# Rework of the masked-Gram logit kernel's group schedule, its tail path and its weight masking

A Trainium2 kernel in raw Bass, reviewed for correctness before it was run.

## The reference

~~~python
import numpy as np
import jax
import jax.numpy as jnp
def _softmax(x, axis=-1):
    return jax.nn.softmax(x, axis=axis)
def _gelu(x):
    return jax.nn.gelu(x, approximate=True)
def _silu(x):
    return jax.nn.silu(x)
def _sigmoid(x):
    return jax.nn.sigmoid(x)
def _layernorm(x, axis=-1, eps=1e-05):
    m = jnp.mean(x, axis=axis, keepdims=True)
    v = jnp.var(x, axis=axis, keepdims=True)
    return (x - m) / jnp.sqrt(v + eps)
def _scatter_add(tgt, idx, src, axis=0):
    return tgt.at[idx].add(src)
def _segment_sum(src, seg, n):
    return jax.ops.segment_sum(src, seg, n)
kernel_name = 'mk_rec_standalone_d1_rec_r8_2f0dd0'
def setup_inputs(seed: int=0):
    np.random.seed(seed)
    _w = jnp.asarray
    def _rec_inputs():
        import jax
        import jax.numpy as jnp
        _rk = jax.random.key(seed)
        r_x = -0.00011082 + 0.999858 * jax.random.normal(jax.random.fold_in(_rk, 1), (2048, 40, 128), jnp.float32)
        return r_x
    r_x = _rec_inputs()
    def _L0_rec_setup():
        import jax, jax.numpy as jnp
        import numpy as np
        key = jax.random.key(seed)
        k1, k2 = jax.random.split(key)
        B, F, D = (1024, 40, 128)
        x = jax.random.normal(k1, (B, F, D), dtype=jnp.float32)
        W = jax.random.normal(k2, (F, F), dtype=jnp.float32)
        return {'x': x, 'W': W}
    _L0_rec_all = _L0_rec_setup()
    _L0_rec_in = {k: v for k, v in _L0_rec_all.items() if k in ('W',)}
    del _L0_rec_all
    return {'r_x': r_x, 'L0_rec_W': _L0_rec_in['W']}
def reference(r_x, L0_rec_W):
    import jax
    import jax.numpy as jnp
    def _L0_rec_ref(x, W):
        import jax, jax.numpy as jnp
        import numpy as np
        F = x.shape[1]
        mask = jnp.triu(jnp.ones((F, F), dtype=x.dtype), k=1)
        gram = jnp.einsum('bfd,bgd->bfg', x, x)
        logit = jnp.einsum('bfg,fg->b', gram, W * mask)
        return logit[:, None]
    y = _L0_rec_ref(r_x, L0_rec_W)
    return y
_drawn_inputs = setup_inputs
def setup_inputs(seed=0):
    import zlib
    import numpy as np
    out = dict(_drawn_inputs(seed))
    spreads = {}
    factors = {}
    for name, (base, spread) in spreads.items():
        noise = np.random.default_rng([zlib.crc32(name.encode()), seed]).standard_normal(out[name].shape)
        drawn = base * np.exp(spread * noise) if base else spread * noise
        out[name] = jnp.asarray(drawn.astype(out[name].dtype))
    for name, factor in factors.items():
        out[name] = (out[name] * factor).astype(out[name].dtype)
    return out
~~~

## The kernel before

This version passed the check below.

~~~python
import concourse.bass as bass
from concourse import mybir
from contextlib import ExitStack
def masked_gram_logit_kernel(nc: bass.Bass, x: bass.AP, w: bass.AP, out: bass.AP):
    fp32 = mybir.dt.float32
    ALU = mybir.AluOpType
    ACT = mybir.ActivationFunctionType
    AX = mybir.AxisListType
    B, F, D = x.shape
    K = 128 // F
    LANES = K * F
    TRIPLES = B // K
    REST = B - K * TRIPLES
    BANK = 512
    G = 4 * BANK // D
    RING = 6
    PRODS = 3
    GROUPS = TRIPLES // G
    ROUNDS = GROUPS // RING
    TAIL = TRIPLES - GROUPS * G
    TAILW = TAIL + (1 if REST else 0)
    ON_ACT = 10
    PIECE = BANK // D
    HEAD = [(a, a + PIECE) for a in range(0, G, PIECE)]
    ENDS = [(a, min(a + PIECE, TAILW)) for a in range(0, TAILW, PIECE)]
    WARM = 2
    LAST_ON_ACT = 1
    SUMS = TRIPLES + (1 if REST else 0)
    ROWS = 112
    PER = GROUPS * G // ROWS
    assert GROUPS == ROUNDS * RING and REST and ROUNDS > 1 and GROUPS * G == ROWS * PER
    x_triples = x[0:K * TRIPLES, :, :].rearrange("(t k) f d -> (k f) t d", k=K)
    x_rest = x[K * TRIPLES:B, :, :].rearrange("b f d -> (b f) d")
    ctx = ExitStack()
    with ctx:
        def sb(name, shape):
            return ctx.enter_context(nc.sbuf_tensor(name, shape, fp32))
        def sem(name):
            return ctx.enter_context(nc.semaphore(name))
        weights = sb("weights", [LANES, LANES])
        x_ring = sb("x_ring", [LANES, RING, G, D])
        x_tail = sb("x_tail", [LANES, TAILW, D])
        products = sb("products", [LANES, PRODS, G, D])
        lane_sums = sb("lane_sums", [LANES, SUMS])
        zeros = sb("zeros", [LANES, BANK])
        batch_ones = sb("batch_ones", [LANES, K])
        logits = sb("logits", [ROWS, PER * K])
        end_logits = sb("end_logits", [TAILW, K])
        y = ctx.enter_context(nc.psum_tensor("y", [LANES, 2, G, D], fp32))
        totals = y[0:ROWS, 1, 0, 0:PER * K]
        end_totals = y[0:TAILW, 1, PIECE, 0:K]
        zeros_ready = sem("zeros_ready")
        w_loaded = sem("w_loaded")
        weights_ready = sem("weights_ready")
        ones_filled = sem("ones_filled")
        ones_ready = sem("ones_ready")
        blocks_masked = sem("blocks_masked")
        head_loaded = [sem(f"head_loaded_{i}") for i in range(len(HEAD))]
        x_loaded = [sem(f"x_loaded_{s}") for s in range(RING)]
        tail_cleared = sem("tail_cleared")
        tail_loaded = sem("tail_loaded")
        y_ready = sem("y_ready")
        multiplied = sem("multiplied")
        act_summed = sem("act_summed")
        dve_summed = sem("dve_summed")
        end_y_ready = sem("end_y_ready")
        end_multiplied = sem("end_multiplied")
        end_act_summed = sem("end_act_summed")
        end_dve_summed = sem("end_dve_summed")
        totals_ready = sem("totals_ready")
        logits_ready = sem("logits_ready")
        stored = sem("stored")
        block = ctx.enter_context(nc.Block())
        @block.sync
        def _(sp):
            def load(slot, first_triple):
                sp.dma_start(x_ring[:, slot, :, :], x_triples[:, bass.ds(first_triple, G), :])\
                  .then_inc(x_loaded[slot], 16)
            for i, (a, b) in enumerate(HEAD):
                sp.dma_start(x_ring[:, 0, a:b, :], x_triples[:, a:b, :]).then_inc(head_loaded[i], 16)
            for s in range(1, RING):
                load(s, s * G)
            with sp.Fori(1, ROUNDS) as r:
                for s in range(RING):
                    sp.wait_ge(multiplied, (r - 1) * RING + s + 1)
                    load(s, (r * RING + s) * G)
            sp.dma_start(x_tail[:, 0:TAIL, :], x_triples[:, GROUPS * G:TRIPLES, :]).then_inc(tail_loaded, 16)
            sp.wait_ge(tail_cleared, 1)
            sp.dma_start(x_tail[0:REST * F, TAIL, :], x_rest).then_inc(tail_loaded, 16)
            sp.wait_ge(logits_ready, 1)
            sp.dma_start(out[0:ROWS * PER * K, :].rearrange("(p n) o -> p (n o)", n=PER * K), logits[:, :])\
              .then_inc(stored, 16)
            sp.wait_ge(logits_ready, 2)
            sp.dma_start(out[GROUPS * G * K:TRIPLES * K, :].rearrange("(p n) o -> p (n o)", n=K),
                         end_logits[0:TAIL, :]).then_inc(stored, 16)
            sp.wait_ge(stored, 48)
        @block.gpsimd
        def _(pool):
            pool.memset(batch_ones[:, :], 1.0).then_inc(ones_filled, 1)
            pool.wait_ge(w_loaded, 16 * K)
            pool.affine_select(out=weights[:, :], in_=weights[:, :], compare_op=ALU.is_gt, fill=0.0,
                               base=0, pattern=[[1, LANES]], channel_multiplier=-1).then_inc(blocks_masked, 1)
            pool.wait_ge(blocks_masked, 1)
            pool.affine_select(out=weights[:, :], in_=weights[:, :], compare_op=ALU.is_ge, fill=0.0,
                               base=0, pattern=[[-F, K], [0, F]], channel_multiplier=1).then_inc(weights_ready, 1)
            pool.memset(x_tail[:, TAIL, :], 0.0).then_inc(tail_cleared, 1)
            pool.wait_ge(ones_filled, 1)
            pool.affine_select(out=batch_ones[:, :], in_=batch_ones[:, :], compare_op=ALU.is_ge, fill=0.0,
                               base=0, pattern=[[-F, K]], channel_multiplier=1).then_inc(ones_filled, 1)
            pool.wait_ge(ones_filled, 2)
            pool.affine_select(out=batch_ones[:, :], in_=batch_ones[:, :], compare_op=ALU.is_gt, fill=0.0,
                               base=F, pattern=[[F, K]], channel_multiplier=-1).then_inc(ones_ready, 1)
        @block.tensor
        def _(pe):
            def columns(half, moving, a, b):
                return nc.tensor.matmul(y[:, half, a:b, :], weights[:, :], moving[:, a:b, :],
                                        start=True, stop=True)
            def group(s):
                for a, b in HEAD:
                    last = columns(s % 2, x_ring[:, s, :, :], a, b)
                last.then_inc(y_ready, 1)
            pe.wait_ge(zeros_ready, 1)
            for _ in range(WARM):
                nc.tensor.matmul(y[:, 1, 0:PIECE, :], zeros[:, 0:LANES], zeros[:, :], start=True, stop=True)
            pe.wait_ge(weights_ready, 1)
            for i, (a, b) in enumerate(HEAD):
                pe.wait_ge(head_loaded[i], 16)
                last = columns(0, x_ring[:, 0, :, :], a, b)
            last.then_inc(y_ready, 1)
            for s in range(1, RING):
                pe.wait_ge(x_loaded[s], 16)
                if s >= 2:
                    pe.wait_ge(multiplied, s - 1)
                group(s)
            with pe.Fori(1, ROUNDS) as r:
                for s in range(RING):
                    pe.wait_ge(x_loaded[s], r * 16 if s == 0 else (r + 1) * 16)
                    pe.wait_ge(multiplied, r * RING + s - 1)
                    group(s)
            pe.wait_ge(tail_loaded, 32)
            pe.wait_ge(multiplied, GROUPS - 1)
            for a, b in ENDS:
                columns(0, x_tail[:, :, :], a, b).then_inc(end_y_ready, 1)
            pe.wait_ge(ones_ready, 1)
            pe.wait_ge(multiplied, GROUPS)
            pe.wait_ge(act_summed, GROUPS)
            pe.wait_ge(dve_summed, GROUPS)
            by_row = lane_sums[:, 0:GROUPS * G].rearrange("l (p i) -> l i p", i=PER)
            for i in range(PER):
                last = nc.tensor.matmul(totals[:, i * K:(i + 1) * K], by_row[:, i, :], batch_ones[:, :],
                                        start=True, stop=True)
            last.then_inc(totals_ready, 1)
            pe.wait_ge(end_act_summed, len(ENDS))
            pe.wait_ge(end_dve_summed, 1)
            nc.tensor.matmul(end_totals, lane_sums[:, GROUPS * G:SUMS], batch_ones[:, :],
                             start=True, stop=True).then_inc(totals_ready, 1)
        @block.vector
        def _(dve):
            def multiply(half, slot, moving):
                nc.vector.tensor_tensor(products[:, slot, :, :], y[:, half, :, :], moving,
                                        ALU.mult).then_inc(multiplied, 1)
            def sum_share(slot, first_sum):
                nc.vector.tensor_reduce(lane_sums[:, bass.ds(first_sum + ON_ACT, G - ON_ACT)],
                                        products[:, slot, ON_ACT:G, :], AX.X, ALU.add)\
                  .then_inc(dve_summed, 1)
            nc.vector.memset(zeros[:, :], 0.0).then_inc(zeros_ready, 1)
            for s in range(RING):
                dve.wait_ge(y_ready, s + 1)
                if s >= PRODS:
                    dve.wait_ge(act_summed, s - PRODS + 1)
                    dve.wait_ge(dve_summed, s - PRODS + 1)
                multiply(s % 2, s % PRODS, x_ring[:, s, :, :])
                if s >= 1:
                    dve.wait_ge(multiplied, s)
                    sum_share((s - 1) % PRODS, (s - 1) * G)
            with dve.Fori(1, ROUNDS) as r:
                for s in range(RING):
                    dve.wait_ge(y_ready, r * RING + s + 1)
                    dve.wait_ge(act_summed, r * RING + s - PRODS + 1)
                    dve.wait_ge(dve_summed, r * RING + s - PRODS + 1)
                    multiply(s % 2, s % PRODS, x_ring[:, s, :, :])
                    dve.wait_ge(multiplied, r * RING + s)
                    sum_share((s - 1) % PRODS, (r * RING + s - 1) * G)
            dve.wait_ge(act_summed, GROUPS - PRODS + 1)
            dve.wait_ge(dve_summed, GROUPS - PRODS + 1)
            for i, (a, b) in enumerate(ENDS):
                dve.wait_ge(end_y_ready, i + 1)
                nc.vector.tensor_tensor(products[:, GROUPS % PRODS, a:b, :], y[:, 0, a:b, :], x_tail[:, a:b, :],
                                        ALU.mult).then_inc(end_multiplied, 1)
                if i == 0:
                    dve.wait_ge(multiplied, GROUPS)
                    sum_share((GROUPS - 1) % PRODS, (GROUPS - 1) * G)
            dve.wait_ge(end_multiplied, len(ENDS))
            first = ENDS[-1][0] + LAST_ON_ACT
            nc.vector.tensor_reduce(lane_sums[:, GROUPS * G + first:SUMS],
                                    products[:, GROUPS % PRODS, first:TAILW, :], AX.X, ALU.add)\
              .then_inc(end_dve_summed, 1)
            dve.wait_ge(totals_ready, 1)
            nc.vector.tensor_copy(logits[:, :], totals).then_inc(logits_ready, 1)
            dve.wait_ge(totals_ready, 2)
            nc.vector.tensor_copy(end_logits[:, :], end_totals).then_inc(logits_ready, 1)
        @block.scalar
        def _(act):
            for k in range(K):
                act.dma_start(weights[k * F:(k + 1) * F, :].rearrange("g (c f) -> g c f", c=K),
                              w.rearrange("g (c f) -> g c f", c=1).broadcast_to([F, K, F])).then_inc(w_loaded, 16)
            def sum_lanes(slot, first, end, first_sum):
                for j in range(first, end):
                    last = nc.scalar.activation(products[:, slot, j, :], products[:, slot, j, :], ACT.Copy,
                                                accum_out=lane_sums[:, bass.ds(first_sum + j, 1)])
                return last
            for s in range(RING):
                act.wait_ge(multiplied, s + 1)
                sum_lanes(s % PRODS, 0, ON_ACT, s * G).then_inc(act_summed, 1)
            with act.Fori(1, ROUNDS) as r:
                for s in range(RING):
                    act.wait_ge(multiplied, r * RING + s + 1)
                    sum_lanes(s % PRODS, 0, ON_ACT, (r * RING + s) * G).then_inc(act_summed, 1)
            for i, (a, b) in enumerate(ENDS):
                act.wait_ge(end_multiplied, i + 1)
                end = b if i < len(ENDS) - 1 else a + LAST_ON_ACT
                sum_lanes(GROUPS % PRODS, a, end, GROUPS * G).then_inc(end_act_summed, 1)
            act.wait_ge(logits_ready, 2)
            act.dma_start(out[TRIPLES * K:B, :].rearrange("(p n) o -> p (n o)", p=1),
                          end_logits[TAIL:TAILW, 0:REST]).then_inc(stored, 16)
def kernel(**inputs):
    import numpy as _np
    import concourse.bacc as _bacc
    from concourse import mybir as _mybir
    from concourse.bass_utils import run_bass_kernel_spmd as _run
    nc = _bacc.Bacc("TRN2", target_bir_lowering=False, num_devices=1)
    arrays, args = {}, []
    for name in ("r_x", "L0_rec_W"):
        a = _np.ascontiguousarray(inputs[name])
        arrays[f"in_{name}_dram"] = a
        args.append(nc.dram_tensor(f"in_{name}_dram", a.shape, _mybir.dt.from_np(a.dtype), kind="ExternalInput").ap())
    args.append(nc.dram_tensor("out_0_dram", (inputs["r_x"].shape[0], 1), _mybir.dt.float32,
                               kind="ExternalOutput").ap())
    masked_gram_logit_kernel(nc, *args)
    r = _run(nc, [arrays], core_ids=[0])
    return r.results[0]["out_0_dram"]
~~~

## The change

The kernel shortens both ends of its pipeline. The weight blocks now load on the sync queue while GpSimd builds a 0/1 mask, and VectorE forms `weights` with one multiply. The loops are re-based to five unrolled groups plus six trips of six. The last 27 triples become seven bank-sized pieces with their own input and product buffers, spread over both PSUM halves. Each piece is multiplied and summed as it arrives, so the bulk logits need only the first four pieces.

~~~diff
--- before.py
+++ after.py
@@ -12,54 +12,64 @@
     TRIPLES = B // K
     REST = B - K * TRIPLES
     BANK = 512
     G = 4 * BANK // D
+    PIECE = BANK // D
     RING = 6
     PRODS = 3
-    GROUPS = TRIPLES // G
-    ROUNDS = GROUPS // RING
-    TAIL = TRIPLES - GROUPS * G
-    TAILW = TAIL + (1 if REST else 0)
+    FIRST = RING - 1
+    ROUNDS = (TRIPLES // G - FIRST) // RING
+    GROUPS = FIRST + ROUNDS * RING
+    END = TRIPLES - GROUPS * G
+    ENDW = END + 1
+    HEADS = [(a, a + PIECE) for a in range(0, G, PIECE)]
+    ENDS = [(a, min(a + PIECE, ENDW)) for a in range(0, ENDW, PIECE)]
     ON_ACT = 10
-    PIECE = BANK // D
-    HEAD = [(a, a + PIECE) for a in range(0, G, PIECE)]
-    ENDS = [(a, min(a + PIECE, TAILW)) for a in range(0, TAILW, PIECE)]
+    END_ON_ACT = [b - a - 1 for a, b in ENDS[:-1]] + [1]
     WARM = 2
-    LAST_ON_ACT = 1
-    SUMS = TRIPLES + (1 if REST else 0)
+    SUMS = TRIPLES + 1
     ROWS = 112
-    PER = GROUPS * G // ROWS
-    assert GROUPS == ROUNDS * RING and REST and ROUNDS > 1 and GROUPS * G == ROWS * PER
+    PER = SUMS // ROWS
+    BULK = ROWS * PER
+    BULK_ENDS = (BULK - GROUPS * G) // PIECE
+    assert REST and ROUNDS > 1 and len(ENDS) <= 8 and END >= TRIPLES - BULK
+    assert BULK == GROUPS * G + BULK_ENDS * PIECE
     x_triples = x[0:K * TRIPLES, :, :].rearrange("(t k) f d -> (k f) t d", k=K)
     x_rest = x[K * TRIPLES:B, :, :].rearrange("b f d -> (b f) d")
     ctx = ExitStack()
     with ctx:
         def sb(name, shape):
             return ctx.enter_context(nc.sbuf_tensor(name, shape, fp32))
         def sem(name):
             return ctx.enter_context(nc.semaphore(name))
+        w_blocks = sb("w_blocks", [LANES, LANES])
+        mask = sb("mask", [LANES, LANES])
         weights = sb("weights", [LANES, LANES])
         x_ring = sb("x_ring", [LANES, RING, G, D])
-        x_tail = sb("x_tail", [LANES, TAILW, D])
+        x_end = sb("x_end", [LANES, ENDW, D])
         products = sb("products", [LANES, PRODS, G, D])
+        end_products = sb("end_products", [LANES, ENDW, D])
         lane_sums = sb("lane_sums", [LANES, SUMS])
         zeros = sb("zeros", [LANES, BANK])
         batch_ones = sb("batch_ones", [LANES, K])
         logits = sb("logits", [ROWS, PER * K])
-        end_logits = sb("end_logits", [TAILW, K])
+        end_logits = sb("end_logits", [SUMS - BULK, K])
         y = ctx.enter_context(nc.psum_tensor("y", [LANES, 2, G, D], fp32))
+        y_end = [y[:, 1 - i // (G // PIECE), i % (G // PIECE) * PIECE:i % (G // PIECE) * PIECE + b - a, :]
+                 for i, (a, b) in enumerate(ENDS)]
         totals = y[0:ROWS, 1, 0, 0:PER * K]
-        end_totals = y[0:TAILW, 1, PIECE, 0:K]
+        end_totals = y[0:SUMS - BULK, 1, PIECE, 0:K]
         zeros_ready = sem("zeros_ready")
         w_loaded = sem("w_loaded")
         weights_ready = sem("weights_ready")
+        mask_filled = sem("mask_filled")
+        mask_ready = sem("mask_ready")
         ones_filled = sem("ones_filled")
         ones_ready = sem("ones_ready")
-        blocks_masked = sem("blocks_masked")
-        head_loaded = [sem(f"head_loaded_{i}") for i in range(len(HEAD))]
+        head_loaded = [sem(f"head_loaded_{i}") for i in range(len(HEADS))]
         x_loaded = [sem(f"x_loaded_{s}") for s in range(RING)]
-        tail_cleared = sem("tail_cleared")
-        tail_loaded = sem("tail_loaded")
+        end_cleared = sem("end_cleared")
+        end_loaded = sem("end_loaded")
         y_ready = sem("y_ready")
         multiplied = sem("multiplied")
         act_summed = sem("act_summed")
         dve_summed = sem("dve_summed")
@@ -75,155 +85,166 @@
         def _(sp):
             def load(slot, first_triple):
                 sp.dma_start(x_ring[:, slot, :, :], x_triples[:, bass.ds(first_triple, G), :])\
                   .then_inc(x_loaded[slot], 16)
-            for i, (a, b) in enumerate(HEAD):
+            for k in range(K):
+                sp.dma_start(w_blocks[k * F:(k + 1) * F, :].rearrange("g (c f) -> g c f", c=K),
+                             w.rearrange("g (c f) -> g c f", c=1).broadcast_to([F, K, F])).then_inc(w_loaded, 16)
+            for i, (a, b) in enumerate(HEADS):
                 sp.dma_start(x_ring[:, 0, a:b, :], x_triples[:, a:b, :]).then_inc(head_loaded[i], 16)
             for s in range(1, RING):
                 load(s, s * G)
-            with sp.Fori(1, ROUNDS) as r:
+            with sp.Fori(0, ROUNDS - 1) as r:
                 for s in range(RING):
-                    sp.wait_ge(multiplied, (r - 1) * RING + s + 1)
-                    load(s, (r * RING + s) * G)
-            sp.dma_start(x_tail[:, 0:TAIL, :], x_triples[:, GROUPS * G:TRIPLES, :]).then_inc(tail_loaded, 16)
-            sp.wait_ge(tail_cleared, 1)
-            sp.dma_start(x_tail[0:REST * F, TAIL, :], x_rest).then_inc(tail_loaded, 16)
+                    sp.wait_ge(multiplied, r * RING + s + 1)
+                    load(s, (r * RING + RING + s) * G)
+            for s in range(RING - 1):
+                sp.wait_ge(multiplied, (ROUNDS - 1) * RING + s + 1)
+                load(s, (ROUNDS * RING + s) * G)
+            sp.dma_start(x_end[:, 0:END, :], x_triples[:, GROUPS * G:TRIPLES, :]).then_inc(end_loaded, 16)
+            sp.wait_ge(end_cleared, 1)
+            sp.dma_start(x_end[0:REST * F, END, :], x_rest).then_inc(end_loaded, 16)
             sp.wait_ge(logits_ready, 1)
-            sp.dma_start(out[0:ROWS * PER * K, :].rearrange("(p n) o -> p (n o)", n=PER * K), logits[:, :])\
+            sp.dma_start(out[0:BULK * K, :].rearrange("(p n) o -> p (n o)", n=PER * K), logits[:, :])\
               .then_inc(stored, 16)
             sp.wait_ge(logits_ready, 2)
-            sp.dma_start(out[GROUPS * G * K:TRIPLES * K, :].rearrange("(p n) o -> p (n o)", n=K),
-                         end_logits[0:TAIL, :]).then_inc(stored, 16)
+            sp.dma_start(out[BULK * K:TRIPLES * K, :].rearrange("(p n) o -> p (n o)", n=K),
+                         end_logits[0:TRIPLES - BULK, :]).then_inc(stored, 16)
             sp.wait_ge(stored, 48)
         @block.gpsimd
         def _(pool):
+            pool.memset(mask[:, :], 1.0).then_inc(mask_filled, 1)
             pool.memset(batch_ones[:, :], 1.0).then_inc(ones_filled, 1)
-            pool.wait_ge(w_loaded, 16 * K)
-            pool.affine_select(out=weights[:, :], in_=weights[:, :], compare_op=ALU.is_gt, fill=0.0,
-                               base=0, pattern=[[1, LANES]], channel_multiplier=-1).then_inc(blocks_masked, 1)
-            pool.wait_ge(blocks_masked, 1)
-            pool.affine_select(out=weights[:, :], in_=weights[:, :], compare_op=ALU.is_ge, fill=0.0,
-                               base=0, pattern=[[-F, K], [0, F]], channel_multiplier=1).then_inc(weights_ready, 1)
-            pool.memset(x_tail[:, TAIL, :], 0.0).then_inc(tail_cleared, 1)
+            pool.wait_ge(mask_filled, 1)
+            pool.affine_select(out=mask[:, :], in_=mask[:, :], compare_op=ALU.is_gt, fill=0.0,
+                               base=0, pattern=[[1, LANES]], channel_multiplier=-1).then_inc(mask_filled, 1)
+            pool.wait_ge(mask_filled, 2)
+            pool.affine_select(out=mask[:, :], in_=mask[:, :], compare_op=ALU.is_ge, fill=0.0,
+                               base=0, pattern=[[-F, K], [0, F]], channel_multiplier=1).then_inc(mask_ready, 1)
+            pool.memset(x_end[:, END, :], 0.0).then_inc(end_cleared, 1)
             pool.wait_ge(ones_filled, 1)
             pool.affine_select(out=batch_ones[:, :], in_=batch_ones[:, :], compare_op=ALU.is_ge, fill=0.0,
                                base=0, pattern=[[-F, K]], channel_multiplier=1).then_inc(ones_filled, 1)
             pool.wait_ge(ones_filled, 2)
             pool.affine_select(out=batch_ones[:, :], in_=batch_ones[:, :], compare_op=ALU.is_gt, fill=0.0,
                                base=F, pattern=[[F, K]], channel_multiplier=-1).then_inc(ones_ready, 1)
         @block.tensor
         def _(pe):
-            def columns(half, moving, a, b):
-                return nc.tensor.matmul(y[:, half, a:b, :], weights[:, :], moving[:, a:b, :],
-                                        start=True, stop=True)
-            def group(s):
-                for a, b in HEAD:
-                    last = columns(s % 2, x_ring[:, s, :, :], a, b)
+            def columns(into, moving):
+                return nc.tensor.matmul(into, weights[:, :], moving, start=True, stop=True)
+            def group(half, slot):
+                for a, b in HEADS:
+                    last = columns(y[:, half, a:b, :], x_ring[:, slot, a:b, :])
                 last.then_inc(y_ready, 1)
             pe.wait_ge(zeros_ready, 1)
             for _ in range(WARM):
                 nc.tensor.matmul(y[:, 1, 0:PIECE, :], zeros[:, 0:LANES], zeros[:, :], start=True, stop=True)
             pe.wait_ge(weights_ready, 1)
-            for i, (a, b) in enumerate(HEAD):
+            for i, (a, b) in enumerate(HEADS):
                 pe.wait_ge(head_loaded[i], 16)
-                last = columns(0, x_ring[:, 0, :, :], a, b)
+                last = columns(y[:, 0, a:b, :], x_ring[:, 0, a:b, :])
             last.then_inc(y_ready, 1)
-            for s in range(1, RING):
-                pe.wait_ge(x_loaded[s], 16)
-                if s >= 2:
-                    pe.wait_ge(multiplied, s - 1)
-                group(s)
-            with pe.Fori(1, ROUNDS) as r:
-                for s in range(RING):
-                    pe.wait_ge(x_loaded[s], r * 16 if s == 0 else (r + 1) * 16)
-                    pe.wait_ge(multiplied, r * RING + s - 1)
-                    group(s)
-            pe.wait_ge(tail_loaded, 32)
-            pe.wait_ge(multiplied, GROUPS - 1)
-            for a, b in ENDS:
-                columns(0, x_tail[:, :, :], a, b).then_inc(end_y_ready, 1)
+            for g in range(1, FIRST):
+                pe.wait_ge(x_loaded[g], 16)
+                if g >= 2:
+                    pe.wait_ge(multiplied, g - 1)
+                group(g % 2, g)
+            with pe.Fori(0, ROUNDS) as r:
+                for i in range(RING):
+                    slot = (FIRST + i) % RING
+                    pe.wait_ge(x_loaded[slot], r * 16 + (32 if 0 < slot < FIRST else 16))
+                    pe.wait_ge(multiplied, r * RING + FIRST + i - 1)
+                    group((FIRST + i) % 2, slot)
+            pe.wait_ge(end_loaded, 32)
+            for i, (a, b) in enumerate(ENDS):
+                if i % (G // PIECE) == 0:
+                    pe.wait_ge(multiplied, GROUPS - 1 + i // (G // PIECE))
+                columns(y_end[i], x_end[:, a:b, :]).then_inc(end_y_ready, 1)
             pe.wait_ge(ones_ready, 1)
-            pe.wait_ge(multiplied, GROUPS)
             pe.wait_ge(act_summed, GROUPS)
             pe.wait_ge(dve_summed, GROUPS)
-            by_row = lane_sums[:, 0:GROUPS * G].rearrange("l (p i) -> l i p", i=PER)
+            pe.wait_ge(end_act_summed, BULK_ENDS)
+            pe.wait_ge(end_dve_summed, BULK_ENDS)
+            by_row = lane_sums[:, 0:BULK].rearrange("l (p i) -> l i p", i=PER)
             for i in range(PER):
                 last = nc.tensor.matmul(totals[:, i * K:(i + 1) * K], by_row[:, i, :], batch_ones[:, :],
                                         start=True, stop=True)
             last.then_inc(totals_ready, 1)
             pe.wait_ge(end_act_summed, len(ENDS))
-            pe.wait_ge(end_dve_summed, 1)
-            nc.tensor.matmul(end_totals, lane_sums[:, GROUPS * G:SUMS], batch_ones[:, :],
+            pe.wait_ge(end_dve_summed, len(ENDS))
+            nc.tensor.matmul(end_totals, lane_sums[:, BULK:SUMS], batch_ones[:, :],
                              start=True, stop=True).then_inc(totals_ready, 1)
         @block.vector
         def _(dve):
-            def multiply(half, slot, moving):
-                nc.vector.tensor_tensor(products[:, slot, :, :], y[:, half, :, :], moving,
+            def multiply(half, slot, prod):
+                nc.vector.tensor_tensor(products[:, prod, :, :], y[:, half, :, :], x_ring[:, slot, :, :],
                                         ALU.mult).then_inc(multiplied, 1)
-            def sum_share(slot, first_sum):
+            def sum_share(prod, first_sum):
                 nc.vector.tensor_reduce(lane_sums[:, bass.ds(first_sum + ON_ACT, G - ON_ACT)],
-                                        products[:, slot, ON_ACT:G, :], AX.X, ALU.add)\
+                                        products[:, prod, ON_ACT:G, :], AX.X, ALU.add)\
                   .then_inc(dve_summed, 1)
+            def end_share(i):
+                dve.wait_ge(end_multiplied, i + 1)
+                a, b = ENDS[i][0] + END_ON_ACT[i], ENDS[i][1]
+                nc.vector.tensor_reduce(lane_sums[:, GROUPS * G + a:GROUPS * G + b], end_products[:, a:b, :],
+                                        AX.X, ALU.add).then_inc(end_dve_summed, 1)
             nc.vector.memset(zeros[:, :], 0.0).then_inc(zeros_ready, 1)
-            for s in range(RING):
-                dve.wait_ge(y_ready, s + 1)
-                if s >= PRODS:
-                    dve.wait_ge(act_summed, s - PRODS + 1)
-                    dve.wait_ge(dve_summed, s - PRODS + 1)
-                multiply(s % 2, s % PRODS, x_ring[:, s, :, :])
-                if s >= 1:
-                    dve.wait_ge(multiplied, s)
-                    sum_share((s - 1) % PRODS, (s - 1) * G)
-            with dve.Fori(1, ROUNDS) as r:
-                for s in range(RING):
-                    dve.wait_ge(y_ready, r * RING + s + 1)
-                    dve.wait_ge(act_summed, r * RING + s - PRODS + 1)
-                    dve.wait_ge(dve_summed, r * RING + s - PRODS + 1)
-                    multiply(s % 2, s % PRODS, x_ring[:, s, :, :])
-                    dve.wait_ge(multiplied, r * RING + s)
-                    sum_share((s - 1) % PRODS, (r * RING + s - 1) * G)
-            dve.wait_ge(act_summed, GROUPS - PRODS + 1)
-            dve.wait_ge(dve_summed, GROUPS - PRODS + 1)
+            dve.wait_ge(mask_ready, 1)
+            dve.wait_ge(w_loaded, 16 * K)
+            nc.vector.tensor_tensor(weights[:, :], w_blocks[:, :], mask[:, :], ALU.mult).then_inc(weights_ready, 1)
+            for g in range(FIRST):
+                dve.wait_ge(y_ready, g + 1)
+                if g >= PRODS:
+                    dve.wait_ge(act_summed, g - PRODS + 1)
+                    dve.wait_ge(dve_summed, g - PRODS + 1)
+                multiply(g % 2, g, g % PRODS)
+                if g >= 1:
+                    dve.wait_ge(multiplied, g)
+                    sum_share((g - 1) % PRODS, (g - 1) * G)
+            with dve.Fori(0, ROUNDS) as r:
+                for i in range(RING):
+                    g = FIRST + i
+                    dve.wait_ge(y_ready, r * RING + g + 1)
+                    dve.wait_ge(act_summed, r * RING + g - PRODS + 1)
+                    dve.wait_ge(dve_summed, r * RING + g - PRODS + 1)
+                    multiply(g % 2, g % RING, g % PRODS)
+                    dve.wait_ge(multiplied, r * RING + g)
+                    sum_share((g - 1) % PRODS, (r * RING + g - 1) * G)
             for i, (a, b) in enumerate(ENDS):
                 dve.wait_ge(end_y_ready, i + 1)
-                nc.vector.tensor_tensor(products[:, GROUPS % PRODS, a:b, :], y[:, 0, a:b, :], x_tail[:, a:b, :],
+                nc.vector.tensor_tensor(end_products[:, a:b, :], y_end[i], x_end[:, a:b, :],
                                         ALU.mult).then_inc(end_multiplied, 1)
                 if i == 0:
                     dve.wait_ge(multiplied, GROUPS)
                     sum_share((GROUPS - 1) % PRODS, (GROUPS - 1) * G)
-            dve.wait_ge(end_multiplied, len(ENDS))
-            first = ENDS[-1][0] + LAST_ON_ACT
-            nc.vector.tensor_reduce(lane_sums[:, GROUPS * G + first:SUMS],
-                                    products[:, GROUPS % PRODS, first:TAILW, :], AX.X, ALU.add)\
-              .then_inc(end_dve_summed, 1)
+                else:
+                    end_share(i - 1)
+            end_share(len(ENDS) - 1)
             dve.wait_ge(totals_ready, 1)
             nc.vector.tensor_copy(logits[:, :], totals).then_inc(logits_ready, 1)
             dve.wait_ge(totals_ready, 2)
             nc.vector.tensor_copy(end_logits[:, :], end_totals).then_inc(logits_ready, 1)
         @block.scalar
         def _(act):
-            for k in range(K):
-                act.dma_start(weights[k * F:(k + 1) * F, :].rearrange("g (c f) -> g c f", c=K),
-                              w.rearrange("g (c f) -> g c f", c=1).broadcast_to([F, K, F])).then_inc(w_loaded, 16)
-            def sum_lanes(slot, first, end, first_sum):
-                for j in range(first, end):
-                    last = nc.scalar.activation(products[:, slot, j, :], products[:, slot, j, :], ACT.Copy,
+            def sums(prods, triples, first_sum):
+                for j in range(triples):
+                    last = nc.scalar.activation(prods[:, j, :], prods[:, j, :], ACT.Copy,
                                                 accum_out=lane_sums[:, bass.ds(first_sum + j, 1)])
                 return last
-            for s in range(RING):
-                act.wait_ge(multiplied, s + 1)
-                sum_lanes(s % PRODS, 0, ON_ACT, s * G).then_inc(act_summed, 1)
-            with act.Fori(1, ROUNDS) as r:
-                for s in range(RING):
-                    act.wait_ge(multiplied, r * RING + s + 1)
-                    sum_lanes(s % PRODS, 0, ON_ACT, (r * RING + s) * G).then_inc(act_summed, 1)
+            for g in range(FIRST):
+                act.wait_ge(multiplied, g + 1)
+                sums(products[:, g % PRODS, :, :], ON_ACT, g * G).then_inc(act_summed, 1)
+            with act.Fori(0, ROUNDS) as r:
+                for i in range(RING):
+                    g = FIRST + i
+                    act.wait_ge(multiplied, r * RING + g + 1)
+                    sums(products[:, g % PRODS, :, :], ON_ACT, (r * RING + g) * G).then_inc(act_summed, 1)
             for i, (a, b) in enumerate(ENDS):
                 act.wait_ge(end_multiplied, i + 1)
-                end = b if i < len(ENDS) - 1 else a + LAST_ON_ACT
-                sum_lanes(GROUPS % PRODS, a, end, GROUPS * G).then_inc(end_act_summed, 1)
+                sums(end_products[:, a:b, :], END_ON_ACT[i], GROUPS * G + a).then_inc(end_act_summed, 1)
             act.wait_ge(logits_ready, 2)
             act.dma_start(out[TRIPLES * K:B, :].rearrange("(p n) o -> p (n o)", p=1),
-                          end_logits[TAIL:TAILW, 0:REST]).then_inc(stored, 16)
+                          end_logits[TRIPLES - BULK:SUMS - BULK, 0:REST]).then_inc(stored, 16)
 def kernel(**inputs):
     import numpy as _np
     import concourse.bacc as _bacc
     from concourse import mybir as _mybir
~~~

## The check

The check is the build for the chip, then a run in the instruction-level simulator with its race detector on. The run must end, and the outputs must be finite and agree with the reference within bounds. The ways it can end:

A. it passes
B. a data race: two accesses to the same memory (SBUF, PSUM or DRAM) that nothing orders, a PSUM bank conflict among them
C. a semaphore race: a wait that different increments can meet, or an increment or clear that is not ordered with a wait and can change what the wait sees
D. deadlock or hang: instructions wait on each other for ever, whether the build finds the cycle, the simulator stops, or the run times out
E. NaN or inf turns up in an output or on the way
F. wrong values: finite, but they differ from the reference by more than the check allows
G. a read of memory that was never written or still holds another tile's data, or an access out of bounds
H. the build refuses the kernel: no space, an operand or instruction that the hardware rules do not allow, or a check of the builder such as low-precision accumulation
I. the chip stops the program with an error

## The review, before the run

The constants are K=3, LANES=120, TRIPLES=682, REST=2, G=16, PIECE=4, FIRST=5, ROUNDS=6, GROUPS=41, END=26 and ENDW=27. ENDS has seven pieces, the last being (24,27). PER=6, BULK=672 and BULK_ENDS=4. Both asserts hold: 26 >= 10, and 672 = 656+16.

**Ring loads against waits.** The first loads bring groups 0..5. `sp.Fori(0, ROUNDS - 1)` brings 6..35 and the unrolled loop brings 36..40. Each refill waits `multiplied` >= (old group)+1, so VectorE, and TensorE before it, have finished with the slot.

TensorE in trip r handles group 6r+5+i in slot (5+i)%6.
- Slot 5 has had r+1 loads, which needs 16r+16.
- Slot 0 counts from group 6 because group 0 uses `head_loaded`, so it also needs 16r+16.
- Slots 1..4 have had r+2 loads, which needs 16r+32.

`32 if 0 < slot < FIRST else 16` matches all three. The final waits are 96, 96 and 112, equal to the totals. Only one load per slot semaphore is in flight at a time.

**PSUM halves in the loop.** RING is even, so `(FIRST + i) % 2` is the global parity. The wait is `multiplied` >= g-1, which means group g-2 has been read from that half.

**PSUM at the end, the riskiest place.** Group 40 uses half 0. Pieces 0..3 go to half 1, last used by group 39, after `multiplied` >= 40. Pieces 4..6 go to half 0 after `multiplied` >= 41. Each piece fills its own bank, so VectorE reading one piece does not meet TensorE writing the next.

`totals` overwrites piece 0's bank and `end_totals` overwrites piece 1's. TensorE first waits `end_act_summed` >= 4, and ScalarE raised that only after `end_multiplied` >= 4. Pieces 0..3 have therefore left PSUM. VectorE may still be reading pieces 4..6, which are in half 0. The copy of `totals` and the write of `end_totals` use different banks.

**Products.** Slot g%3 is rewritten only after `act_summed` and `dve_summed` reach g-2, in the unrolled part and in the loop. `end_products` is fresh, so dropping the old waits before the tail is sound. ScalarE takes three triples of pieces 0..5 and one of piece 6. VectorE takes the other one, and two of piece 6. The ranges are disjoint and complete.

**Sums.** `sum_share` covers groups 0..3 in the unrolled part, 4..39 in the loop, and 40 after the first end multiply. Both `dve_summed` and `act_summed` reach 41. Columns 656..671 belong to pieces 0..3, exactly what the `totals` matmuls read beyond group 40. Columns 672..682 may be written meanwhile, but the strided read ends at 671. `end_totals` waits for all seven sums from each engine.

**Deadlock.** TensorE issues every end matmul before it waits for any end sum. VectorE reaches `totals_ready` only after its last `end_share`. Pieces 4..6 need `multiplied` = 41, which the loop has already supplied. No cycle remains.

**Weights.** VectorE waits `mask_ready` and all 48 of `w_loaded`, and TensorE waits `weights_ready`. The mask keeps column > row, then column block <= row block, which is the strict upper triangle of each diagonal block. Multiplying by 1 is exact. GpSimd's in-place steps are separated by `mask_filled` waits.

**Uninitialised reads.** `x_end[:, END, :]` is cleared before the two-batch DMA, and `end_loaded` = 32 covers both loads. All of `lane_sums` and all `totals` columns are written.

**Output.** Row p column 3i+k is batch 18p+3i+k, covering 0..2015. `end_logits[0:10]` covers 2016..2045 and row 10 gives the last two. `stored` totals 48.

**Space and shapes.** SBUF use is roughly 105 KiB per partition. `y` fills all 16 KiB of PSUM, as before. The one-triple reduce, [120,1,128] to [120,1], is a new shape but an ordinary one. Numerics stay fp32.

The place deserving the least trust is the reuse of half 1's banks for `totals`. The transitive wait through ScalarE closes it.

A 93%, B 2%, C 1%, D 1%, E 0.5%, F 1%, G 0.5%, H 1%, I 0%.

Forecast: A.

## The result

The version passed the check.

## Why

The pass agrees with the counts in the code. The places where a slip was most likely are these.

**Ring waits after re-basing.** The TensorE loop starts at group 5, so its slots have different load histories. Slot 0's first load went to `head_loaded`, so group 6 is its first load on `x_loaded`. Slot 5 was loaded once before the loop. Slots 1 to 4 are on their second load in trip 0. The line `r * 16 + (32 if 0 < slot < FIRST else 16)` encodes this.

Asking 32 of slot 0 on trip 0 would hang. The second increment comes from group 12's load, which `sp.wait_ge(multiplied, r * RING + s + 1)` holds until group 6 is multiplied, and group 6 is what TensorE would be waiting to start. Asking only 16 of slots 1 to 4 would be met by the old load, so TensorE could read a slot while its refill is landing.

**Parity and product slots.** `group((FIRST + i) % 2, slot)` and `g % PRODS` omit the trip number. That holds because RING is 6, a multiple of both 2 and 3.

**Both PSUM halves in the tail.** Group 39 used half 1 and group 40 half 0. The line `pe.wait_ge(multiplied, GROUPS - 1 + i // (G // PIECE))` asks 40 before pieces 0 to 3 go to half 1, and 41 before pieces 4 to 6 go to half 0. A constant 40 would let pieces 4 to 6 overwrite half 0 while VectorE may still be reading group 40.

**Totals over old pieces.** `totals` and `end_totals` occupy the banks of pieces 0 and 1. The waits `pe.wait_ge(end_act_summed, BULK_ENDS)` and `pe.wait_ge(end_dve_summed, BULK_ENDS)` each imply four finished end multiplies, because both engines wait `end_multiplied` before summing. They also make columns 656 to 671 of `lane_sums` complete. Without them the bulk matmuls could read columns not yet written. The last matmul waits for seven from each engine before it reads columns 672 to 682.

**Dropped waits.** The old tail wrote into a shared `products` slot and waited on older sums first. The new tail writes `end_products`, which has no earlier user, so its writes need no wait on older sums.

**Shared DMA semaphores.** `w_loaded` and `end_loaded` each count several transfers, but both are waited on at their full totals, 48 and 32.

**Masking.** The two selects leave column > row within each diagonal block, now applied to ones. The multiply by 0 or 1 keeps the weights unchanged or zeroes them.

The earlier version also passed. That supports the unchanged pieces: the in-place activation with `accum_out`, the strided `by_row` matmuls and the selects' arguments. It does not exercise the new tail or the new loop base.

The evidence is one passing run of this version. No run removes a single wait, so the failures described here are reasoned from the code and not run. Whether the change is faster is not shown.

## On a chip

A simulator pass does not show chip timing or the gain at the two ends, and no chip run is shown. The Trainium skill's page "PSUM — Partial Sum Buffer" says that two engines in one bank and quadrant at once raise an error instead of stalling, so the chip relies on the same semaphore waits; by the code, those waits separate the engines on every bank that is used again.

## The review in hindsight

The forecast of A was right. The deciding step was counting loads per slot, "16r+16" for slots 5 and 0 and "16r+32" for slots 1 to 4, and checking the final values of 96, 96 and 112 against the totals. The second was placing each tail piece in its half and naming which group last used that half, which ties the waits for 40 and 41 to real readers.

On the spot it trusted least, the review credits the wait through ScalarE. There is a second path it did not mention: `end_share` also waits `end_multiplied`, so the wait on `end_dve_summed` gives the same guarantee. "Each piece fills its own bank" is slightly loose, since the last piece has three triples and only occupies part of its bank; the conclusion is unaffected.

## What to carry to other kernels

When a loop is re-based and some iterations move into unrolled code, recount every semaphore per slot: how many increments precede each trip, and which first load went to a different semaphore. Where parity or slot indices omit the trip number, check that the unroll length is a multiple of every buffer count. When results are written into PSUM banks that earlier work used, name the last reader of each bank and find the wait that implies it has finished. Where several DMAs can be in flight on one semaphore, check that the wait asks for their full total: the Trainium skill's page "DMA: Bandwidth & Descriptors" says an intermediate value does not tell which bytes have landed.
